# A change to a kernel

A Trainium2 kernel in Tile. Each change is traced through the code before it is run; then its result is given, and at the end why.

## The inputs

From the reference program:

~~~python
kernel_name = 'mk_conv_preact_d4_conv_nhwc16_321fe6'
~~~

The reference program's inputs, by name, type and shape:

~~~text
x: float32 [1024, 16, 16, 16]
L0_conv_core0: float32 [1, 16, 16, 16]
L0_conv_core1: float32 [16, 16, 16, 16]
L0_conv_core2: float32 [16, 16, 16, 1]
L1_conv_conv1_w: float32 [16, 1, 3, 3]
L1_conv_conv1_b: float32 [16]
L1_conv_conv2_w: float32 [16, 1, 3, 3]
L1_conv_conv2_b: float32 [16]
L1_conv_fc0_w: float32 [128, 48]
L1_conv_fc0_b: float32 [128]
L1_conv_fc1_w: float32 [16, 128]
L1_conv_fc1_b: float32 [16]
L2_conv_filters: float32 [3, 3, 16, 16]
L2_conv_bias: float32 [16]
L3_conv_conv1_w: float32 [16, 1, 3, 3]
L3_conv_conv1_b: float32 [16]
L3_conv_conv2_w: float32 [16, 1, 3, 3]
L3_conv_conv2_b: float32 [16]
L3_conv_fc0_w: float32 [128, 48]
L3_conv_fc0_b: float32 [128]
L3_conv_fc1_w: float32 [16, 128]
L3_conv_fc1_b: float32 [16]
~~~

## The kernel

This version passes the check below.

~~~python
from collections import defaultdict
from contextlib import ExitStack
import concourse.bass as bass
import concourse.tile as tile
from concourse import mybir
from concourse._compat import with_exitstack
from concourse.masks import make_identity
F32 = mybir.dt.float32
BF16 = mybir.dt.bfloat16
AF = mybir.ActivationFunctionType
ALU = mybir.AluOpType
AX = mybir.AxisListType
ENG = mybir.EngineType
ORDERED = {ENG.PE}
PSUM = bass.MemoryType.PSUM
B, S, C = 1024, 16, 16
P = 128
NB = 512
NCH = B // NB
NL = 32
HID = 128
GN_EPS = 1e-5
ALIVE = 0.1
TERMS = [
    ((0, 0),),
    ((0, 1),),
    ((0, 1), (1, 0)),
    ((0, 2), (1, 1)),
    ((0, 2), (1, 1), (2, 0)),
    ((1, 1), (2, 0)),
    ((1, 2), (2, 1)),
    ((2, 1),),
    ((2, 2),),
]
XPATS = [(0, 1), (2, None), (None, 0), (1, 2)]
def row_tiles(r):
    lines = defaultdict(list)
    for s in range(3):
        ch, w = divmod(3 * r + s, S)
        if ch < C:
            lines[ch, w].append(s)
        else:
            for kw in range(3):
                if 0 <= w + kw - 1 < S:
                    lines[ch, w + kw - 1].append((s, kw))
    tiles = defaultdict(lambda: [None, None])
    for (ch, w), terms in lines.items():
        what = terms[0] if ch < C else TERMS.index(tuple(sorted(terms)))
        tiles[ch, w // 2][w % 2] = what
    return [(ch, pair, tuple(v)) for (ch, pair), v in sorted(tiles.items())]
TRIPLES = [
    [(None, 0), (2, 4), (6, 8)],
    [(0, 2), (4, 6), (8, None)],
    [(0, 1), (5, 6), (8, None)],
    [(None, 0), (2, 3), (7, 8)],
]
NSLOT = 24
def triple(wo):
    k, w = divmod(3 * wo, S)
    if w >= S - 2:
        n = 2 if w == S - 1 else 3
        return n, 12 + 3 * n
    return w % 2, 6 * k + 3 * (w % 2)
def channel(q, k, g):
    return 12 * q + 3 * ((k - g) % 4) + k
@with_exitstack
def conv_preact_kernel(ctx: ExitStack, tc: tile.TileContext, a: dict, out: bass.AP):
    nc = tc.nc
    V, A, G, T = nc.vector, nc.scalar, nc.gpsimd, nc.tensor
    ctx.enter_context(tc.manual_schedule(engines=ORDERED))
    const = ctx.enter_context(tc.tile_pool(name="const", bufs=1))
    big = ctx.enter_context(tc.tile_pool(name="big", bufs=1))
    dram = ctx.enter_context(tc.tile_pool(name="dram", bufs=1, space=bass.MemoryType.DRAM))
    XN = [big.tile([P, NL, NB], F32, tag=f"xn{i}", name=f"xn{i}") for i in range(2)]
    xf = [
        [dram.tile([8, 4, P, NB], F32, tag=f"xf{l}_{n}", name=f"xf{l}_{n}") for n in range(NCH)]
        for l in range(5)
    ]
    pool = {}
    def stage(es, sb, ps):
        for key, sizes, kw in (("sb", sb, {}), ("ps", ps, {"space": PSUM})):
            p = es.enter_context(
                tc.tile_pool(name=f"{key}{len(pool)}", bufs=1, reuse_waits="tile", **kw)
            )
            pool[key] = p, sizes
        pool[len(pool)] = None
    def work(shape, tag, name, dt=F32):
        p, sizes = pool["sb"]
        return p.tile(shape, dt, tag=tag, name=name, bufs=sizes[tag])
    def bank(shape, tag, name):
        p, sizes = pool["ps"]
        return p.tile(shape, F32, tag=tag, name=name, bufs=sizes[tag])
    def psum(shape, name):
        return bank(shape, "m", name)
    flip, on_vector = [0], [False]
    def evac(dst, src):
        flip[0] ^= 1
        if flip[0] and not on_vector[0]:
            A.copy(dst, src)
        else:
            V.tensor_copy(dst, src)
    ident = const.tile([P, P], F32, tag="ident", name="ident")
    make_identity(nc, ident)
    def cst(name, shape, dt=F32):
        return const.tile(shape, dt, tag=name, name=name)
    gind = cst("gind", [P, 2, 8])
    gm_in = cst("gm_in", [P, 8, 8, 2])
    V.tensor_reduce(gind[:, 0], ident.rearrange("p (w g i) -> p g w i", g=8, i=2), AX.XY, ALU.add)
    V.tensor_scalar(
        gm_in, gind[:, 0].unsqueeze(1).unsqueeze(3).broadcast_to([P, 8, 8, 2]), 1.0 / 512, None,
        ALU.mult,
    )
    gm_in = gm_in.rearrange("p w g i -> p (w g i)")
    gm_wc = cst("gm_wc", [P, 4, 8, 4])
    V.tensor_reduce(gind[:, 1], ident.rearrange("p (w g i) -> p g w i", g=8, i=4), AX.XY, ALU.add)
    V.tensor_scalar(
        gm_wc, gind[:, 1].unsqueeze(1).unsqueeze(3).broadcast_to([P, 4, 8, 4]), 1.0 / 512, None,
        ALU.mult,
    )
    gm_wc = gm_wc.rearrange("p w g i -> p (w g i)")
    gm_cw = cst("gm_cw", [P, P])
    V.memset(gm_cw, 0.0)
    gv_cw = cst("gv_cw", [P, 2, 16])
    V.memset(gv_cw, 0.0)
    for hf in range(2):
        rows = slice(64 * hf, 64 * hf + 64)
        V.memset(gm_cw[rows, rows], 1.0 / 512)
        V.memset(gv_cw[rows, hf], 1.0 / 512)
    sel = cst("sel", [P, 2, 64])
    sel_c = cst("sel_c", [P, 2])
    V.tensor_reduce(
        sel_c, ident.rearrange("p (q f j) -> p f j q", q=4, f=2)[:, :, 0], AX.X, ALU.add
    )
    V.tensor_copy(sel, sel_c.unsqueeze(2).broadcast_to([P, 2, 64]))
    sel = sel.rearrange("p f m -> p (f m)")
    tri = cst("tri", [P, S])
    eq = cst("eq", [P, S])
    V.tensor_reduce(eq, ident.rearrange("p (c h) -> p h c", h=S), AX.X, ALU.add)
    V.tensor_copy(tri, eq)
    V.tensor_tensor(tri[:, 1:S], tri[:, 1:S], eq[:, 0 : S - 1], ALU.add)
    V.tensor_tensor(tri[:, 0 : S - 1], tri[:, 0 : S - 1], eq[:, 1:S], ALU.add)
    alive_w = cst("alive_w", [P, 3, 4, 2, S], BF16)
    V.memset(alive_w, 0.0)
    V.tensor_copy(
        alive_w[:, 1].rearrange("p c v h -> p (c v) h"), tri.unsqueeze(1).broadcast_to([P, 8, S])
    )
    al_c = cst("al_c", [P, 2])
    V.tensor_reduce(al_c, ident.rearrange("p (m v h) -> p v m h", v=2, h=S), AX.XY, ALU.add)
    for d, v in ((0, 1), (2, 0)):
        V.tensor_scalar(
            alive_w[:, d, :, 1 - v], tri.unsqueeze(1).broadcast_to([P, 4, S]), al_c[:, v : v + 1],
            None, ALU.mult,
        )
    pack = cst("pack", [P, 833])
    nca = dict(
        xw=pack[:, 0:512].rearrange("p (n k) -> p n k", n=4),
        bt=pack[:, 512:768],
        w1=pack[:, 768:832].rearrange("p (v m) -> p v m", v=2),
        b1=pack[:, 832:833],
    )
    def nca_weights(pre, room):
        L = {}
        fz = dram.tile([3, S + 2, HID], F32, tag=pre + "fz", name=pre + "fz")
        L["wy"] = wy = dram.tile([3, 4, 2, S, NSLOT, HID], F32, tag=pre + "wy", name=pre + "wy")
        L["pack"] = dram.tile([P, 833], F32, tag=pre + "pk", name=pre + "pk")
        flat = room.rearrange("p n b -> p (n b)")
        def tmp(rows, line, lo, n):
            return flat[0:rows, NB * line + lo : NB * line + lo + n]
        fc0n, fc1n = tmp(HID, 0, 0, 48), tmp(16, 0, 64, HID)
        ones, cb, b0 = tmp(16, 0, 192, 48), tmp(48, 0, 240, 1), tmp(HID, 0, 241, 1)
        fc0t, fcb = tmp(16, 1, 0, 3 * HID), tmp(48, 2, 0, 3 * HID)
        ind = tmp(48, 3, 0, 768).rearrange("p (s r) -> p s r", s=3)
        fs = tmp(9, 5, 0, S * HID)
        tk = tmp(9, 9, 0, 32 * len(TERMS)).rearrange("p (n c) -> p n c", c=32)
        tp = tmp(9, 14, 0, 72 * len(TERMS)).rearrange("p (n f m) -> p n f m", f=2, m=36)
        pk = tmp(P, 10, 0, 833)
        fold_e = [tmp(P, 12, 0, 2 * NB), tmp(P, 3, 0, 2 * NB)]
        zero = tmp(32, 0, 256, HID)
        def inputs():
            nc.sync.dma_start(fc0n, a[pre + "fc0_w"])
            nc.sync.dma_start(fc1n, a[pre + "fc1_w"])
            nc.sync.dma_start(b0, a[pre + "fc0_b"].unsqueeze(1))
            V.memset(zero, 0.0)
            V.memset(ones, 1.0)
            V.memset(cb, 0.0)
            V.memset(ind, 1.0)
            for j in range(2):
                nc.sync.dma_start(
                    cb[16 * j + 16 : 16 * j + 32], a[pre + f"conv{j + 1}_b"].unsqueeze(1)
                )
            for m in range(8):
                nc.sync.dma_start(pk[16 * m : 16 * m + 16, 832:833], a[pre + "fc1_b"].unsqueeze(1))
            for s in range(3):
                for base, step in ((s, 1), (15 - s, -1)):
                    G.affine_select(
                        out=ind[:, s], in_=ind[:, s], pattern=[[3 * step, 256]], base=base,
                        channel_multiplier=-16 * step, compare_op=ALU.is_ge, fill=0.0,
                    )
        def dense0():
            pt = psum([16, 3, HID], pre + "pt")
            for s in range(3):
                T.transpose(pt[:, s], fc0n[:, 16 * s : 16 * s + 16], ident)
            evac(fc0t, pt.rearrange("p s k -> p (s k)"))
            nc.sync.dma_start(
                fz[:, 1 : S + 1].rearrange("s h k -> h s k"), fc0t.rearrange("p (s k) -> p s k", s=3)
            )
            nc.sync.dma_start(fz[:, 0], zero[0:3])
            nc.sync.dma_start(fz[:, S + 1], zero[0:3])
        def bias_lines():
            pf = psum([48, 3 * HID], pre + "pf")
            T.matmul(pf, ones, fc0t, start=True, stop=True)
            V.tensor_scalar(fcb, pf, cb, None, ALU.mult)
        def bias_rows():
            pb = psum([HID, 256], pre + "pb")
            for s in range(3):
                T.matmul(
                    pb, fcb[:, HID * s : HID * s + HID], ind[:, s], start=s == 0, stop=s == 2
                )
            V.tensor_scalar(pk[:, 512:768], pb, b0, None, ALU.add)
        def dense1():
            pt = psum([P, 16], pre + "pt1")
            T.transpose(pt, fc1n, ident[0:16, 0:16])
            V.memset(pk[:, 768:832], 0.0)
            for par in range(2):
                evac(pk[:, 768 + 48 * par : 784 + 48 * par], pt)
        def xpats():
            xw = pk[:, 0:512].rearrange("p (n k) -> p n k", n=4)
            V.memset(xw, 0.0)
            for n, pat in enumerate(XPATS):
                for v, s in enumerate(pat):
                    if s is not None:
                        nc.sync.dma_start(xw[16 * v : 16 * v + 16, n], fz[s, 1 : S + 1])
            for g in range(1, 4):
                nc.sync.dma_start(xw[32 * g : 32 * g + 32], xw[0:32])
            nc.sync.dma_start(L["pack"], pk)
        def taps():
            V.memset(tk, 0.0)
            for j in range(2):
                kw_kh_c = a[pre + f"conv{j + 1}_w"].rearrange("c o i j -> (o i) j c")
                for n, terms in enumerate(TERMS):
                    for s, kw in terms:
                        with nc.allow_non_contiguous_dma(reason="48 values"):
                            nc.sync.dma_start(
                                tk[3 * s : 3 * s + 3, n, 16 * j : 16 * j + 16], kw_kh_c[kw]
                            )
            for s in range(3):
                for kh in range(3):
                    nc.sync.dma_start(
                        fs[3 * s + kh : 3 * s + kh + 1],
                        fz[s, 2 - kh : 18 - kh].rearrange("h k -> (h k)").unsqueeze(0),
                    )
            V.memset(tp, 0.0)
        def order():
            for f in range(2):
                for k in range(3 - f):
                    for g in range(4):
                        qs = [q for q in (1, 2, 3) if channel(q, k, g) + f >= C]
                        c0 = channel(qs[0], k, g) + f - C
                        col = 12 * k + 4 * (qs[0] - 1) + g
                        G.tensor_copy(
                            tp[:, :, f, col : col + 4 * len(qs) - 3 : 4],
                            tk[:, :, c0 : c0 + 12 * len(qs) - 11 : 12],
                        )
            for n, pats in enumerate(TRIPLES):
                for i, pat in enumerate(pats):
                    for v in range(2):
                        if pat[v] is None:
                            for s in slots(n, i):
                                nc.sync.dma_start(
                                    wy.rearrange("q g v h s k -> v s (q g) h k")[v, s],
                                    zero[0:12].unsqueeze(1).broadcast_to([12, S, HID]),
                                )
        def slots(n, i):
            return [6 * k + 3 * n + i for k in range(3)] if n < 2 else [12 + 3 * n + i]
        def fold(n):
            def go():
                for f in range(2):
                    uses = []
                    for m, pats in enumerate(TRIPLES):
                        for i, pat in enumerate(pats):
                            over = m == 2 and i > 0 or m == 3 and i > 1
                            if over == bool(f):
                                for v in range(2):
                                    if pat[v] == n:
                                        ks = range(3) if m < 2 else [m - 2]
                                        uses += zip(ks, slots(m, i), [v] * 3)
                    if not uses:
                        continue
                    e = fold_e[f]
                    for a2 in range(2):
                        pe = psum([P, NB], pre + "pe")
                        for hh in range(2):
                            h0 = NB * (2 * hh + a2)
                            T.matmul(
                                pe[64 * hh : 64 * hh + 36], tp[:, n, f], fs[:, h0 : h0 + NB],
                                start=True, stop=True,
                            )
                        for hh in range(2):
                            rows = slice(64 * hh, 64 * hh + 36)
                            evac(e[rows, NB * a2 : NB * a2 + NB], pe[rows])
                    for k, s, v in uses:
                        for hh in range(2):
                            r0 = 64 * hh + 12 * k
                            nc.sync.dma_start(
                                wy.rearrange("q g v h s k -> v s (q g) h k")[
                                    v, s, :, 8 * hh : 8 * hh + 8
                                ],
                                e[r0 : r0 + 12].rearrange("p (h k) -> p h k", h=8),
                            )
            return go
        steps = [inputs, 8, dense0, 4, bias_lines, 4, bias_rows, dense1, xpats, taps, 8, order, 4]
        return L, steps + [x for n in range(len(TERMS)) for x in (fold(n), 10)]
    conv = {}
    def conv_weights(room):
        fw = cst("fw", [P, 3, 4, C, 2])
        hw = cst("hw", [P, 3, C, 2])
        b2 = conv["b2"] = cst("b2", [P, 1])
        fn = room[:, 0:384].rearrange("p (y w o) -> p y w o", y=3, w=8)
        hn = cst("hn", [P, 3, C])
        V.memset(room[:, 0:384], 0.0)
        V.memset(hn, 0.0)
        V.memset(hw, 0.0)
        f = a["L2_conv_filters"]
        with nc.allow_non_contiguous_dma(reason="weights"):
            for w in range(8):
                for kw in range(3):
                    if 0 <= w + kw - 1 < 8:
                        wi = w + kw - 1
                        nc.sync.dma_start(
                            fn[32 * (wi // 2) + wi % 2 : 32 * (wi // 2) + 32 : 2, :, w],
                            f[:, kw].rearrange("y i o -> i y o"),
                        )
            nc.sync.dma_start(hn[0:32:2], f[:, 2].rearrange("y i o -> i y o"))
            nc.sync.dma_start(hn[97:128:2], f[:, 0].rearrange("y i o -> i y o"))
            for m in range(4):
                for v in range(2):
                    nc.sync.dma_start(
                        b2[32 * m + v : 32 * m + 32 : 2], a["L2_conv_bias"].unsqueeze(1)
                    )
        def spread():
            for y in range(3):
                V.tensor_copy(fw[:, y], fn[:, y].rearrange("p (w v) o -> p w o v", v=2))
            V.tensor_copy(hw[0:32, :, :, 1], hn[0:32])
            V.tensor_copy(hw[96:128, :, :, 0], hn[96:128])
        conv["fw"] = fw.rearrange("p y w o v -> p y (w o v)")
        conv["hw"] = hw.rearrange("p y o v -> p y (o v)")
        conv["spread"] = spread
    g_dram = dram.tile([S, 16, S, 256], F32, tag="g_dram", name="g_dram")
    w_dram = dram.tile([NL, 2, P, 16 * P], F32, tag="w_dram", name="w_dram")
    c0 = cst("c0", [P, S, S])
    def train_setup(room):
        flat = room.rearrange("p n b -> p (n b)")
        c0n = flat[:, 0:32].rearrange("p (t k) -> p t k", t=2)
        c2 = flat[0:16, 512:768]
        c1n = flat[:, 1024:1536].rearrange("p (t f) -> p t f", t=2)
        nc.sync.dma_start(
            c1n,
            a["L0_conv_core1"].rearrange("k o i q -> (k o) (i q)").rearrange("(t p) f -> p t f", p=P),
        )
        nc.sync.dma_start(c2, a["L0_conv_core2"].rearrange("r o i k -> r (o i k)"))
        nc.sync.dma_start(
            c0n, a["L0_conv_core0"].rearrange("r o i k -> (r o i) k").rearrange("(t p) k -> p t k", p=P)
        )
        c1t = flat[0:16, 2048:6144].rearrange("p (t i m) -> p t i m", t=2, i=S)
        for t in range(2):
            for i2 in range(0, S, 4):
                pt = psum([16, 4, P], "pc1")
                for j in range(4):
                    T.transpose(pt[:, j], c1n[:, t, 16 * (i2 + j) : 16 * (i2 + j) + 16], ident)
                evac(c1t[:, t, i2 : i2 + 4], pt)
        for t in range(2):
            g = flat[:, 6144 + 4096 * t : 10240 + 4096 * t].rearrange("p (o j i) -> p o j i", o=S, j=S)
            for i2 in range(0, S, 2):
                pg = psum([P, 2, S, S], "pg")
                for j in range(2):
                    T.matmul(pg[:, j], c1t[:, t, i2 + j], c2, start=True, stop=True)
                evac(g[:, :, i2 : i2 + 2, :].rearrange("p o j i -> p j o i"), pg)
            nc.sync.dma_start(
                g_dram[:, 8 * t : 8 * t + 8].rearrange("o k q f -> (k q) o f"),
                g.rearrange("p o j i -> p o (j i)"),
            )
        pt = psum([16, 2, P], "pc0")
        for t in range(2):
            T.transpose(pt[:, t], c0n[:, t], ident)
        for t in range(2):
            evac(
                c0[0:16, :, 8 * t : 8 * t + 8].rearrange("p i o -> p o i"),
                pt[:, t].rearrange("p (o i) -> p o i", i=S),
            )
        for g in range(1, 4):
            nc.sync.dma_start(c0[32 * g : 32 * g + 16], c0[0:16])
    def line_sum(parts, name, own):
        st = {}
        def first():
            if own:
                st["t"] = parts[0]()
                return add(parts[1])()
            st["t"] = work([P, 2, NB], "t4", name)
            V.tensor_tensor(st["t"], parts[0](), parts[1](), ALU.add)
        def add(p):
            return lambda: V.tensor_tensor(st["t"], st["t"], p(), ALU.add)
        def last():
            st["s"] = work([P, NB], "s", name + "s")
            V.tensor_tensor(st["s"], st["t"][:, 0], st["t"][:, 1], ALU.add)
        return st, [(1.2, first)] + [(1.2, add(p)) for p in parts[2:]] + [(0.8, last)]
    def squares(X, l0, n, on_act):
        def piece(l):
            def go():
                q = work([P, 2, NB], "t4", "sq")
                if on_act:
                    A.activation(q, X[:, l : l + 2], AF.Square)
                else:
                    V.tensor_tensor(q, X[:, l : l + 2], X[:, l : l + 2], ALU.mult)
                return q
            return go
        return [piece(l) for l in range(l0, l0 + n, 2)]
    def each(X, l0, n, m, op):
        def piece(l):
            def go():
                part = X[:, l : l + 2]
                V.tensor_tensor(part, part, m().unsqueeze(1).broadcast_to([P, 2, NB]), op)
            return (1.2, go)
        return [piece(l) for l in range(l0, l0 + n, 2)]
    def rstd(st):
        def root():
            st["t"] = work([P, NB], "s", "t")
            A.activation(st["t"], st["ve"], AF.Sqrt)
        def newton():
            ve, t = st["ve"], st["t"]
            r = st["r"] = work([P, NB], "n", "r")
            V.reciprocal(r, t)
            V.tensor_tensor(t, r, r, ALU.mult)
            V.tensor_tensor(t, t, ve, ALU.mult)
            V.tensor_scalar(t, t, -0.5, 1.5, ALU.mult, ALU.add)
            V.tensor_tensor(r, r, t, ALU.mult)
        return [2, root, 3, (6, newton)]
    def norm_lines(X, gm, on_act=True):
        parts = [lambda l=l: X[:, l : l + 2] for l in range(0, NL, 2)]
        s1, steps = line_sum(parts, "s1", False)
        s2, more = line_sum(squares(X, 0, NL, on_act), "s2", True)
        st = {}
        def mean():
            st["m"] = psum([P, NB], "pmean")
            T.matmul(st["m"], gm, s1["s"], start=True, stop=True)
        def var():
            st["v"] = psum([P, NB], "pvar")
            T.matmul(st["v"], gm, s2["s"], start=True, stop=True)
        def keep():
            st["ve"] = work([P, NB], "n", "ve")
            V.tensor_scalar(st["ve"], st["v"], GN_EPS, None, ALU.add)
        steps = steps + [3, mean, 2] + each(X, 0, NL, lambda: st["m"], ALU.subtract)
        steps += more + [3, var, 2, keep] + rstd(st)
        return steps + each(X, 0, NL, lambda: st["r"], ALU.mult)
    def norm_cw(X, on_act):
        steps, st = [], {}
        for q in range(4):
            l0 = 8 * q
            parts = [lambda l=l: X[:, l : l + 2] for l in range(l0, l0 + 8, 2)]
            s1, more1 = line_sum(parts, "s1", False)
            s2, more2 = line_sum(squares(X, l0, 8, on_act), "s2", True)
            def mean(q=q, s1=s1):
                st["m"] = psum([P, NB], "pmean")
                T.matmul(st["m"], gm_cw, s1["s"], start=True, stop=True)
            def var(q=q, s2=s2):
                st["v"] = psum([P, NB], "pvar")
                rows = slice(32 * q, 32 * q + 32)
                T.matmul(
                    st["v"][rows], gv_cw.rearrange("p f j -> p (f j)"), s2["s"],
                    start=True, stop=True,
                )
            def keep(q=q):
                if q == 0:
                    st["ve"] = work([P, NB], "n", "ve")
                rows = slice(32 * q, 32 * q + 32)
                V.tensor_scalar(st["ve"][rows], st["v"][rows], GN_EPS, None, ALU.add)
            steps += more1 + [3, mean, 2] + each(X, l0, 8, lambda: st["m"], ALU.subtract)
            steps += more2 + [3, var, 2, keep]
        def spread(q):
            def go():
                st["p"] = psum([P, NB], "pr")
                rows = slice(32 * q, 32 * q + 32)
                T.matmul(st["p"], sel[rows], st["r"][rows], start=True, stop=True)
            return go
        steps += rstd(st) + [4]
        for q in range(4):
            steps += [spread(q), 2] + each(X, 8 * q, 8, lambda: st["p"], ALU.mult)
        return steps
    def load_wc(X, src):
        return [
            lambda wh=wh, h=h: nc.sync.dma_start(X[:, 16 * wh + h : 16 * wh + h + 4], rows_wc(src, wh, h, 4))
            for wh in range(2)
            for h in range(0, S, 4)
        ]
    def load_cw(X, src):
        return [
            lambda q=q, w=w: nc.sync.dma_start(
                X[:, 8 * q + w : 8 * q + w + 4], src[w : w + 4, q].rearrange("w p b -> p w b")
            )
            for q in range(4)
            for w in (0, 4)
        ]
    def tile_cw(t, i):
        return t[i % 8, i // 8]
    def rows_wc(t, wh, h, n=1):
        t = t[4 * wh : 4 * wh + 4].rearrange("w q (c h) b -> (w q c) h b", h=S)
        return t[:, h : h + n]
    def rows_in(t, w):
        return t[w // 2].rearrange("q (c v h) b -> v (q c) h b", v=2, h=S)[w % 2]
    def input_steps(X, n):
        steps = []
        def load(h, xs):
            for bg in range(4):
                b0 = n * NB + bg * P
                x = work([P, 4, S, C], "xi", "xin")
                nc.sync.dma_start(
                    x.rearrange("p h w c -> p (h w c)"),
                    a["x"][b0 : b0 + P, h : h + 4].rearrange("b h w c -> b (h w c)"),
                )
                xs.append(x)
        def turn(h, j, wh, xs):
            pt = psum([P, 4, P], "ptin")
            for bg in range(4):
                T.transpose(
                    pt[:, bg], xs[bg][:, j, 8 * wh : 8 * wh + 8].rearrange("p w c -> p (w c)"), ident
                )
            evac(X[:, 16 * wh + h + j], pt.rearrange("p g b -> p (g b)"))
        for h in range(0, S, 4):
            xs = []
            steps += [lambda h=h, xs=xs: load(h, xs), 8]
            for j in range(4):
                for wh in range(2):
                    steps.append(lambda h=h, j=j, wh=wh, xs=xs: turn(h, j, wh, xs))
        for w in range(S):
            steps.append(
                lambda w=w: nc.sync.dma_start(
                    rows_in(xf[0][n], w),
                    X[16 * (w % 8) : 16 * (w % 8) + 16, 16 * (w // 8) : 16 * (w // 8) + 16],
                )
            )
        return steps
    def output_steps(n):
        steps = []
        def load(h, st):
            st["x"] = work([P, 2, NB], "xs", "xs")
            st["o"] = work([P, 4, 2, P], "xo", "xo")
            for w in range(S):
                nc.sync.dma_start(
                    st["x"][16 * (w % 8) : 16 * (w % 8) + 16, w // 8], rows_in(xf[4][n], w)[:, h]
                )
        def turn(bg, st):
            pt = psum([P, 2, P], "ptout")
            for wh in range(2):
                T.transpose(pt[:, wh], st["x"][:, wh, bg * P : bg * P + P], ident)
            evac(st["o"][:, bg], pt)
        def store(h, st):
            nc.sync.dma_start(
                out[n * NB : n * NB + NB, h].rearrange("(g b) w c -> b g (w c)", g=4),
                st["o"].rearrange("p g w c -> p g (w c)"),
            )
        sts = [{} for _ in range(S)]
        steps += [lambda: load(0, sts[0]), 4]
        for h in range(S):
            if h + 1 < S:
                steps.append((0, lambda h=h: load(h + 1, sts[h + 1])))
            for bg in range(4):
                steps.append(lambda h=h, bg=bg: turn(bg, sts[h]))
            steps.append((0, lambda h=h: store(h, sts[h])))
        return steps
    def layer_train(X, n):
        st = {}
        def gload(i):
            q, w2 = divmod(i, 8)
            g = st["g", i // 2] = work([P, 4, 256], "gq", "gq")
            for r in range(4):
                nc.sync.dma_start(
                    g[32 * r : 32 * r + 16], g_dram[4 * q + r, :, 2 * w2 : 2 * w2 + 4]
                )
        def wload(i, ih):
            w = st["w", i, ih] = work([P, S, 4, 2, S], "w", "w")
            if n > 0:
                nc.sync.dma_start(w.rearrange("p i c v o -> p (i c v o)"), w_dram[i, ih])
        def build(i, ih):
            wload(i, ih)
            pw = [bank([P, 2, S, S], "w", "pw") for _ in range(4)]
            g, w = st["g", i // 2], st["w", i, ih]
            for v in range(2):
                for r in range(4):
                    T.matmul(
                        pw[r][:, v],
                        g[32 * r : 32 * r + 16, 2 * (i % 2) + v, P * ih : P * ih + P],
                        c0[32 * r : 32 * r + 16],
                        start=True, stop=True,
                    )
            for r in range(4):
                evac(w[:, :, r].rearrange("p i v o -> p v i o"), pw[r])
            nc.sync.dma_start(w_dram[i, ih], w.rearrange("p i c v o -> p (i c v o)"))
        def fetch(i):
            st["r", i] = work([P, NB], "r", "res0")
            nc.sync.dma_start(st["r", i], tile_cw(xf[0][n], i))
        def prepare(i, k):
            if i >= NL:
                return
            if n > 0:
                if k in (0, 4):
                    wload(i, k // 4)
                return
            if k == 0 and i % 2 == 1 and i + 1 < NL:
                gload(i + 1)
            if k in (0, 4):
                build(i, k // 4)
        def start():
            if n == 0:
                gload(0)
            for k in range(8):
                prepare(0, k)
            fetch(0)
        def piece(i, k):
            def go():
                if k == 0:
                    st["po"] = bank([P, NB], "o", "po0")
                po = st["po"]
                for j in range(4 * k, 4 * k + 4):
                    ih, i1 = divmod(j, S)
                    T.matmul(
                        po, st["w", i, ih][:, i1].rearrange("p c v o -> p (c v o)"),
                        X[:, 16 * ih + i1], start=j == 0, stop=j == NL - 1,
                    )
                prepare(i + 1, k)
                if k == 0 and i + 1 < NL:
                    fetch(i + 1)
                if k == 7:
                    r = st["r", i]
                    V.tensor_tensor(r, r, po, ALU.add)
                    nc.sync.dma_start(tile_cw(xf[1][n], i), r)
            return go
        return start, [piece(i, k) for i in range(NL) for k in range(8)]
    def layer_conv(X, n):
        st = {}
        def start():
            fetch(0)
        def fetch(h):
            for wh in range(2):
                r = st["r", wh, h] = work([P, NB], "r", "res2")
                nc.sync.dma_start(r.unsqueeze(1), rows_wc(xf[2][n], wh, h))
        def piece(h):
            def go():
                if h + 1 < S:
                    fetch(h + 1)
                ys = [y for y in range(3) if 0 <= h + y - 1 < S]
                po = [bank([P, NB], "o", "po2") for _ in range(2)]
                def inner(y):
                    for wh in range(2):
                        T.matmul(
                            po[wh], conv["fw"][:, y], X[:, 16 * wh + h + y - 1],
                            start=y == ys[0], stop=y == ys[-1],
                        )
                for y in ys[:-1]:
                    inner(y)
                for y in ys:
                    for wh in range(2):
                        rows, cols = (slice(0, 32), slice(96, 128))[:: 1 - 2 * wh]
                        T.matmul(
                            po[wh][cols], conv["hw"][rows, y], X[rows, 16 * (1 - wh) + h + y - 1],
                            start=False, stop=False,
                        )
                inner(ys[-1])
                for wh in range(2):
                    r = st["r", wh, h]
                    V.scalar_tensor_tensor(r, po[wh], conv["b2"], r, ALU.add, ALU.add)
                    nc.sync.dma_start(rows_wc(xf[3][n], wh, h), r.unsqueeze(1))
            return go
        return start, [piece(h) for h in range(S)]
    def layer_nca(X, n, l, L, xo=None):
        st = {}
        quads = [(q, w2, v) for q in range(4) for w2 in range(8) for v in range(2)]
        AHEAD = 3
        BANKS, SKEW = 6, (0, 1, 2, 1)
        def rows_of(q, w2, v):
            return [16 * (4 * q + j) + 2 * w2 + v for j in range(4)]
        def weights(m):
            if m >= len(quads):
                return
            q, w2, v = quads[m]
            n, slot = triple(2 * w2 + v)
            if q > 0:
                st["wq", m] = work([P, 3, HID], "wq", "wq")
                nc.sync.dma_start(
                    st["wq", m],
                    L["wy"][q - 1].rearrange("g v h s k -> (g v h) s k")[:, slot : slot + 3],
                )
            if n < 2:
                return
            nx = st["nx", m] = work([P, 2, NB], "nx", "nx")
            for r in rows_of(q, w2, v):
                tiles = row_tiles(r)
                g = tiles[0][0] % 4
                over = [t[0] % C for t in tiles if t[0] % 4 != g]
                c, n1 = over[0], len(over)
                nc.sync.dma_start(
                    nx[32 * g : 32 * g + 32, 0:n1],
                    X[32 * (c % 4) : 32 * (c % 4) + 32, 8 * (c // 4) : 8 * (c // 4) + n1],
                )
        def fetch(i):
            r = st["r", *divmod(i, 8)] = work([P, NB], "r", "res1")
            nc.sync.dma_start(r, tile_cw(xf[l][n], i))
        def start():
            st["m"] = work([P, 8, NB], "mask", "mask", BF16)
            for m in range(AHEAD):
                weights(m)
        def fc1(q, w2, v, hid):
            if v == 0:
                st["po"] = bank([P, NB], "o", "po1")
            po = st["po"]
            for j in range(4):
                T.matmul(
                    po[32 * j : 32 * j + 32], nca["w1"][:, v], hid[j], start=v == 0, stop=v == 1
                )
            if v == 1:
                finish(q, w2, po)
        def finish(q, w2, po):
            if q == 0:
                V.tensor_scalar(
                    st["f", w2][64:96], po[96:128], nca["b1"][96:128], ALIVE, ALU.add, ALU.is_gt
                )
            u = st["u", q, w2] = work([P, NB], "u", "u")
            V.scalar_tensor_tensor(u, po, nca["b1"], X[:, 8 * q + w2], ALU.add, ALU.add)
            if q > 0:
                residual(q, w2)
                return
            def masked():
                for w in range(w2 - 1 if w2 else 0, 8 if w2 == 7 else w2):
                    mask(w)
                    residual(0, w)
            after(2, masked)
        def flags(w2):
            f = st["f", w2] = work([P, NB], "f", "flags", BF16)
            V.tensor_scalar(f[96:128], X[96:128, w2], ALIVE, None, ALU.is_gt)
        def mask(w2):
            m = st["m"][:, w2]
            cnt = []
            for rg in (slice(96, 128), slice(64, 96)):
                pc = bank([P, NB], "h", "pcnt")
                ds = [d for d in range(3) if 0 <= w2 + d - 1 < 8]
                for d in ds:
                    T.matmul(
                        pc, alive_w[rg, d].rearrange("p c v h -> p (c v h)"),
                        st["f", w2 + d - 1][rg], start=d == ds[0], stop=d == ds[-1],
                    )
                cnt.append(pc)
            V.tensor_scalar(m, cnt[0], 0.5, None, ALU.is_gt)
            V.scalar_tensor_tensor(m, cnt[1], 0.5, m, ALU.is_gt, ALU.mult)
        def residual(q, w2):
            u, r = st["u", q, w2], st["r", q, w2]
            G.tensor_tensor(u, u, st["m"][:, w2], ALU.mult)
            G.tensor_tensor(r, r, u, ALU.add)
            if xo is None:
                nc.sync.dma_start(tile_cw(xf[l + 1][n], 8 * q + w2), r)
                return
            after(5, lambda: turn(q, w2, r))
        def turn(q, w2, r):
            pt = psum([P, 4, 4, 2, S], "ptx")
            for bg in range(4):
                T.transpose(
                    pt[:, bg].rearrange("p c v h -> p (c v h)"), r[:, bg * P : bg * P + P], ident
                )
            for v in range(2):
                evac(
                    xo[:, :, :, 2 * w2 + v, 4 * q : 4 * q + 4].rearrange("p g h c -> p g c h"),
                    pt[:, :, :, v],
                )
        later = []
        def after(n, fn):
            later.append((st["slot"] + n, fn))
        def plan():
            todo = [[] for _ in range(4)]
            for m, quad in enumerate(quads):
                for j, r in enumerate(rows_of(*quad)):
                    todo[row_tiles(r)[0][0] % 4].append((m, j, row_tiles(r)))
            left, ready = [4] * len(quads), [0.0] * len(quads)
            now, evacs, free_at, t, begun, f = [None] * 4, 0.0, [], 0, 0, 0
            while f < len(quads):
                if left[f] == 0 and ready[f] <= t:
                    yield f
                    f, t = f + 1, t + 1
                    continue
                free_at = [b for b in free_at if b > t]
                out = []
                for g in range(4):
                    if now[g] is None and todo[g] and begun >= SKEW[g] and todo[g][0][0] <= f + 2:
                        if len(free_at) + sum(x is not None for x in now) < BANKS:
                            now[g] = [*todo[g].pop(0), 0]
                    if now[g] is not None:
                        m, j, tiles, k = now[g]
                        out.append((m, j, k))
                        now[g][3] += 1
                        if k == len(tiles) - 1:
                            evacs = max(evacs, t + 1.15) + 0.75
                            free_at.append(evacs)
                            left[m], ready[m], now[g] = left[m] - 1, max(ready[m], evacs), None
                yield out
                t, begun = t + 1, begun + 1
        def step(slot):
            def go():
                t = st["slot"]
                if isinstance(slot, int):
                    q, w2, v = quads[slot]
                    fc1(q, w2, v, [st["hid", slot, j] for j in range(4)])
                else:
                    for x in slot:
                        tile_of_row(*x)
                due = [fn for n, fn in later if n <= t]
                later[:] = [x for x in later if x[0] > t]
                for fn in due:
                    fn()
                st["slot"] = t + 1
            return go
        def tile_of_row(m, j, k):
            q, w2, v = quads[m]
            r = rows_of(q, w2, v)[j]
            tiles = row_tiles(r)
            if k == 0:
                if st.setdefault("begun", -1) < m:
                    st["begun"] = m
                    weights(m + AHEAD)
                    if v == 0:
                        fetch(8 * q + w2)
                        if q == 0:
                            flags(w2)
                st["ph", m, j] = bank([P, NB], "h", "ph")
            ph = st["ph", m, j]
            ch, pair, pat = tiles[k]
            g = tiles[0][0] % 4
            rg = slice(32 * g, 32 * g + 32)
            if ch < C:
                w = nca["xw"][rg, XPATS.index(pat)]
            else:
                w = st["wq", m][rg, TRIPLES[triple(2 * w2 + v)[0]].index(pat)]
            x = X[rg, 8 * (ch % C // 4) + pair] if ch % 4 == g else st["nx", m][rg, pair]
            T.matmul(ph, w, x, start=k == 0, stop=k == len(tiles) - 1)
            if k == len(tiles) - 1:
                h = st["hid", m, j] = work([P, NB], "hid", "hid")
                A.activation(h, ph, AF.Relu, bias=nca["bt"][:, r : r + 1])
        def rest():
            while later:
                step([])()
        st["slot"] = 0
        return start, [step(slot) for slot in plan()] + [rest]
    def run(layer, loads=(), bg=(), lo=0.0, hi=1.0):
        start, main = layer
        start()
        for step in loads:
            step()
        bg = [b if isinstance(b, tuple) else (b, None) if not callable(b) else (1, b) for b in bg]
        total, spent, n = sum(b[0] for b in bg), 0.0, 0
        for i, step in enumerate(main):
            step()
            part = ((i + 1) / len(main) - lo) / (hi - lo)
            while n < len(bg) and (spent < total * part or i == len(main) - 1):
                spent += bg[n][0]
                if bg[n][1] is not None:
                    bg[n][1]()
                n += 1
    def put(L):
        return lambda: nc.sync.dma_start(pack, L["pack"])
    X0, X1 = XN
    gn = dict(t4=3, s=2, n=2)
    with ExitStack() as es:
        stage(es, dict(gn, xi=8), dict(m=8))
        train_setup(X1)
        for step in input_steps(X0, 0) + norm_lines(X0, gm_in):
            step = step[1] if isinstance(step, tuple) else step
            if callable(step):
                step()
    L1, make1 = nca_weights("L1_conv_", X1[:, 0:16])
    L3, make3 = nca_weights("L3_conv_", X1[:, 16:32])
    with ExitStack() as es:
        stage(es, dict(gn, w=3, gq=2, r=2, xi=4, t4=2), dict(o=2, w=4, m=2))
        run(
            layer_train(X0, 0),
            (),
            [lambda: conv_weights(X1[:, 8]), 20, lambda: conv["spread"]()] + make1 + make3
            + input_steps(X1, 1) + norm_lines(X1, gm_in),
        )
        run(layer_train(X1, 1), [put(L1)] + load_cw(X0, xf[1][0]), norm_cw(X0, True), 0.1)
    nca_sb = dict(gn, s=1, wq=5, mask=1, f=4, hid=8, u=3, r=3, nx=1)
    nca_ps = dict(h=6, o=1, m=1)
    conv_sb, conv_ps = dict(gn, r=6), dict(o=6, m=2)
    on_vector[0] = True
    with ExitStack() as es:
        stage(es, nca_sb, nca_ps)
        run(layer_nca(X0, 0, 1, L1), load_cw(X1, xf[1][1]), norm_cw(X1, False), 0.08)
        run(layer_nca(X1, 1, 1, L1), load_wc(X0, xf[2][0]), norm_lines(X0, gm_wc, False), 0.08)
    with ExitStack() as es:
        stage(es, conv_sb, conv_ps)
        run(layer_conv(X0, 0), load_wc(X1, xf[2][1]), norm_lines(X1, gm_wc), 0.1)
        run(layer_conv(X1, 1), [put(L3)] + load_cw(X0, xf[3][0]), norm_cw(X0, True), 0.1)
    with ExitStack() as es:
        stage(es, nca_sb, nca_ps)
        run(layer_nca(X0, 0, 3, L3), load_cw(X1, xf[3][1]), norm_cw(X1, False), 0.08)
    with ExitStack() as es:
        stage(es, dict(nca_sb, xs=2, xo=2), nca_ps)
        xo = X0.rearrange("p n b -> p (n b)").rearrange("p (g h w c) -> p g h w c", g=4, h=S, w=S)
        run(layer_nca(X1, 1, 3, L3, xo), (), output_steps(0))
        for h in range(0, S, 8):
            for g in range(4):
                b0 = NB + g * P
                nc.sync.dma_start(
                    out[b0 : b0 + P, h : h + 8].rearrange("b h w c -> b (h w c)"),
                    xo[:, g, h : h + 8].rearrange("p h w c -> p (h w c)"),
                )
_INS = ["x", "L0_conv_core0", "L0_conv_core1", "L0_conv_core2"]
for _l in ("L1_conv_", "L3_conv_"):
    _INS += [_l + n for n in ("conv1_w", "conv1_b", "conv2_w", "conv2_b", "fc0_w", "fc0_b", "fc1_w", "fc1_b")]
_INS += ["L2_conv_filters", "L2_conv_bias"]
def kernel(**inputs):
    import numpy as _np
    import concourse.bacc as _bacc
    from concourse.bass_utils import run_bass_kernel_spmd as _run
    nc = _bacc.Bacc("TRN2", target_bir_lowering=False, num_devices=1)
    arrays, args = {}, {}
    for name in _INS:
        v = _np.ascontiguousarray(inputs[name])
        arrays[f"in_{name}_dram"] = v
        args[name] = nc.dram_tensor(
            f"in_{name}_dram", v.shape, mybir.dt.from_np(v.dtype), kind="ExternalInput"
        ).ap()
    out = nc.dram_tensor("out_0_dram", (B, S, S, C), F32, kind="ExternalOutput").ap()
    with tile.TileContext(nc) as tc:
        conv_preact_kernel(tc, args, out)
    r = _run(nc, [arrays], core_ids=[0])
    return r.results[0]["out_0_dram"]
~~~

## The check

Each version is built for the chip and then run in the instruction-level simulator with its race detector on. The run must end, and the outputs must be finite and agree with the reference within bounds. A version can fail by a data race, a semaphore race, a deadlock, NaN or inf, wrong values, a read of memory that it has not written, or a refusal by the build. The simulator fills memory that was never written with NaN and refuses most reads of bytes that still belong to an earlier tile. Tile gives a tile its slot at its first write; tiles of one tag take their slots in the order in which the code first writes them, while other ready work may be reordered; a deadlock over slots is found when the kernel is built.

## Change 1, to the kernel above

~~~diff
--- before.py
+++ after.py
@@ -11,7 +11,7 @@
 ALU = mybir.AluOpType
 AX = mybir.AxisListType
 ENG = mybir.EngineType
-ORDERED = {ENG.PE}
+ORDERED = {ENG.PE, ENG.DVE, ENG.Activation, ENG.Pool}
 PSUM = bass.MemoryType.PSUM
 B, S, C = 1024, 16, 16
 P = 128
@@ -80,7 +80,7 @@
     def stage(es, sb, ps):
         for key, sizes, kw in (("sb", sb, {}), ("ps", ps, {"space": PSUM})):
             p = es.enter_context(
-                tc.tile_pool(name=f"{key}{len(pool)}", bufs=1, reuse_waits="tile", **kw)
+                tc.tile_pool(name=f"{key}{len(pool)}", bufs=1, **kw)
             )
             pool[key] = p, sizes
         pool[len(pool)] = None
~~~

### Trace

1. The diff, by hunk.
- Hunk 1: `ORDERED` grows from `{ENG.PE}` to PE, DVE, Activation and Pool, and feeds `tc.manual_schedule(engines=ORDERED)`. It touches the queue order of every `V`, `A` and `G` instruction.
- Hunk 2: `reuse_waits="tile"` leaves every `stage` pool. It touches what the tiles of all `work` and `bank` tags wait for when their pool lies on a released pool's bytes: t4, s, n, w, r, u, f, hid, h, o, m and the rest.

2. Data, shapes, operands. No instruction, index or `bufs` count changes. The builder's handling of `manual_schedule` and `reuse_waits` is not printed. By its name the first holds the listed engines in program order; SP's DMAs stay unlisted.

3. What program order can break. If each allocation of a tag with b slots comes after the last traced access to the tile b allocations earlier, program order is itself a legal schedule. A cycle needs a first write whose slot is released only by a later instruction on a now-ordered engine, or one behind it. The tags t4, s, n, m, u, r, f, h, hid and w are counted below.

4. t4 with 2 slots (train stage). In `line_sum` with `own`, `first` takes piece 0 as `st["t"]` (slot 0), piece 1 takes slot 1 and is read at once by `add`. Piece 2 reuses slot 1 after that add. Does s1's accumulator still hold a slot? Its `last` read it before `mean`, ahead of `more`. Two suffice.

5. s and n. With `s=1`: s1's sum is read by `mean`, s2's by `var`, then `root` writes `t`, read by `newton`. Each is finished before the next. n holds `ve` and `r`; the next norm's `keep` follows all `each(... st["r"] ...)` steps or the `spread` matmuls.

6. m with 1 bank. pmean is read by the subtracts before pvar; pvar by `keep` before the next pmean; each `pr` by its multiplies. In the last run, `ptout` and `ptx` are each allocated, written and evacuated inside one call, so none is held across another.

7. u and r, 3 slots each, in the q=0 pass of `layer_nca`. `finish(0, w2)` writes u(w2) on DVE. `masked` runs 2 slots later and covers `range(w2-1 if w2 else 0, 8 if w2==7 else w2)`: nothing for w2=0, w=0 for w2=1, w=2 for w2=3, w=6,7 for w2=7. u(3) needs u(0), released in masked(1), long before. u(1,0) needs u(0,5), released in masked(6). Closed for u.

8. r. `fetch` is traced when quad m=2·w2 begins, and `plan` allows `todo[g][0][0] <= f + 2`. r(3) is fetched at m=6, so f ≥ 4; it needs r(0), released by masked(1), due 2 slots after fc1 of quad 3. fetch(3) can precede that release by one slot. Does this close a cycle? The writer is an SP DMA, which is unlisted; r(3)'s first reader is `residual(0,3)` in masked(4). masked(1) needs flags 0,1 and PE counts, none fed by r(3). In the last run `after(5, turn)` holds r five slots longer; `turn` needs only PE, bank m and DVE evacuation, and r's next reader comes quads later. The weights DMAs are reorderable around the waiting fetch.

9. f, 4 slots, the riskiest, since `flags` is on DVE. flags(w2) is traced when m=2·w2 begins. f(w) is last read by mask(w+1), in masked(w+2), 2 slots after fc1 of quad 2w+5. flags(4) at m=8 needs f(0), read in masked(2), due after fc1 of quad 5. m=8 requires f ≥ 6, one slot after that fc1 at the earliest. Traced there, flags(4) would block DVE ahead of masked(2). The readers of f(0) are PE matmuls into `pcnt` banks, not DVE. Do they need DVE behind flags(4)? The first `pc` reads f(0) rows 96:128, the second rows 64:96, both before the two `V` reads of `cnt`. Their h banks come from `ph` tiles released by ACT Relu; earlier `pcnt` banks were read by DVE in masked(1). PE work between needs `hid`, weights, and `po` read by `finish`, traced before. f(0) is released without DVE. mask(2) reads f(1..3); the same holds one step on for flags(5) to flags(7).

10. h, 6 banks, and hid, 8 slots. At most four `ph` are open, one per g, plus two `pcnt`: six. hid holds four per quad, rows up to f+2 may begin, so a ninth hid can wait on fc1 of quad f. Ordered ACT then stalls: are quad f's own Relus behind it? Each `todo[g]` is in quad order, lanes start with skew ≤ 2 slots, and `fc1` is yielded as soon as `ready[f]` passes, about two slots after the last tile. A row of quad f+2 needs all of f+1's row first, several tiles each; lane drift is bounded by tile counts of 2 to 4. With slot order already fixed per tag, an unreleased hid ahead of a needed one would be a cycle independent of ACT order.

11. Train stage and Pool. w (3 slots): w(i+1,1) is allocated at k=4, when w(i,0) was last read in k=3. pw uses 4 of 4 banks, evacuated within `build`. Pool's `residual`, `affine_select` and `order` copies depend only on earlier-traced work.

12. Hunk 2. The default pool mode still releases a tile after all its accessors; what waits it emits is not printed, so no race follows from the printed lines.

13. Weighing. No certain fault. A slot deadlock is possible, chiefly `flags` on ordered DVE, closed by `T.matmul(pc, ... st["f", w2 + d - 1][rg] ...)` releasing f on PE. A pass is forecast.

Verdict before the run: it passes the check (chance of passing: 66 in 100).

### Result

The version deadlocked.

~~~text
DeadlockException: Deadlock detected!
Tile xs_13878 (needed by I-13880, InstDMACopy from kernel.py::547) is waiting for a slot of tag 'xs' (without tag= or offset=, a tile's tag is its name) of pool 'sb7' (bufs=2); all of that tag's slots are held by xs_13489, xs_13654.
Tile wq_14206 (needed by I-14207, InstDMACopy from kernel.py::687) is waiting for a slot of tag 'wq' (without tag= or offset=, a tile's tag is its name) of pool 'sb7' (bufs=5); all of that tag's slots are held by wq_13988, wq_14017, wq_14071, wq_14123, wq_14175.
Tile nx_14208 (needed by I-14209, InstDMACopy from kernel.py::699) is waiting for a slot of tag 'nx' (without tag= or offset=, a tile's tag is its name) of pool 'sb7' (bufs=1); all of that tag's slots are held by nx_13715.
Tile flags_13753 (needed by I-13754, InstTensorScalarPtr from kernel.py::737) is waiting for a slot of tag 'f' of pool 'sb7' (bufs=4); all of that tag's slots are held by flags_13485, flags_13541, flags_13595, flags_13678.
Tile ptout_13771 (needed by I-13772, InstMatmult from kernel.py::553) is waiting for a slot of tag 'm' of pool 'ps7' (bufs=1); all of that tag's slots are held by ptx_13764.
Tile res1_13751 (needed by I-13752, InstDMACopy from kernel.py::705) is waiting for a slot of tag 'r' of pool 'sb7' (bufs=3); all of that tag's slots are held by res1_13539, res1_13593, res1_13676.
If the tiles on a line above must be live at the same time, raise bufs= for their tag or give some of them another tag.
  line 928, in kernel: with tile.TileContext(nc) as tc:
~~~

## Trying a fix

In pool `sb7`, `flags_13753` is w2=4: it waits for a fifth `f` slot while w2=0 to 3 hold all four. The w2=0 tile is last read by `mask(1)` in `masked(2)`, traced after quad 5's `fc1`, yet `flags(4)` is traced when quad 8 begins, possibly earlier. Step 9 saw that order but missed PE's path: `ptout_13771` waits for `m`, held by `ptx_13764`, whose `V.tensor_copy` is likely behind `flags_13753` on DVE. The mask matmuls likely follow `ptout` on PE, closing the cycle. Adding `ENG.DVE` to `ORDERED` set it off. The flags write must follow that mask. `finish(0, w2)` serves: it writes the other 32 rows, and no reader comes sooner. An extra `f` slot costs SBUF and relies on a count.

~~~diff
--- before.py
+++ after.py
@@ -720,4 +720,5 @@
         def finish(q, w2, po):
             if q == 0:
+                flags(w2)
                 V.tensor_scalar(
                     st["f", w2][64:96], po[96:128], nca["b1"][96:128], ALIVE, ALU.add, ALU.is_gt
@@ -825,6 +826,4 @@
                     if v == 0:
                         fetch(8 * q + w2)
-                        if q == 0:
-                            flags(w2)
                 st["ph", m, j] = bank([P, NB], "h", "ph")
             ph = st["ph", m, j]
~~~

`flags(w2)` now comes with `fc1` of quad 2*w2+1, while the slot's old tile is last read two slots after `fc1` of quad 2*w2-3, always earlier in the trace. Four slots suffice and no space is added. `X` is unchanged there and `masked` still reads later. The `xs`, `wq`, `nx` and `r` waits belong to unlisted DMAs and should clear. The remaining risk is a second slot cycle later in the last stage, or a race from the default pool mode. Chance of passing: 82 in 100.

The patched version passed the check.

The run confirms that tracing `flags(w2)` in `finish` clears the deadlock, for the check only, since the patched version was not run on a chip. "The flags write must follow that mask" holds in the last run, with DVE ordered, the `turn` transposes through the one `m` bank in between and four `f` slots; a fifth slot would let it come earlier. The patch cures the fault and keeps all four engines ordered and the default pool mode; it gives up writing the flags ahead of the quad's tiles.

## Why change 1 failed

The deciding rule, from the code and the message: a first write on an ordered engine must not need a slot whose release depends on later work of that engine, also by way of another engine's queue. Before the change only PE was ordered, so a DVE copy out of the single `m` bank could overtake a waiting flags write.

The Trainium skill, "PSUM — Partial Sum Buffer", states that VectorE's queue is strict FIFO and matmuls keep program order.

On a chip. The build stops while the instructions are being ordered, so no program exists and nothing reaches a chip.

The trace in hindsight. Step 9's list, "PE work between needs `hid`, weights, and `po` read by `finish`", holds only the layer's own matmuls. It left out `after(5, lambda: turn(q, w2, r))` and the `turn` steps of `output_steps(0)`, both PE transposes into the one `m` bank. So its conclusion "f(0) is released without DVE" is false in the last run, and step 13, which rests its forecast on that release, fails with it.

Counting slots would have shown it. Rows with q=0 have two tiles, so quads likely advance every three slots; `turn(0, 0)` is due 2 + 5 slots after `fc1` of quad 3, which is then one slot after `fc1` of quad 5, beside `flags(4)`.

Step 6's "none is held across another" treated trace order as release; the evacuation runs on the blocked DVE. Step 8 named "bank m and DVE evacuation" without joining it to `flags`. Step 10's "2 to 4" tiles is loose: `row_tiles` gives 2 or 3. Its bank count, four open `ph` plus two `pcnt`, leaves out `ph` tiles still waiting for their Relu: `plan` lets open and waiting ones together reach `BANKS` = 6 before any `pcnt`. That is not part of this cycle, and the patched version passed with it.

To carry over. When a change forces an engine into program order and a first write on it is traced before the accesses that free its slot, list every instruction queued ahead of those accesses on their engine, deferred and background steps included. Check whether any of them, or the freeing accesses themselves, needs a slot or a result that only later work of the newly ordered engine gives.
